# A change to a kernel

A Trainium2 kernel in Tile. Each change is traced through the code before it is run; then its result is given, and at the end why.

## The inputs

From the reference program:

~~~python
kernel_name = 'mk_decoder_postln_d1_seqx_r2_0d2d95'
~~~

The reference program's inputs, by name, type and shape:

~~~text
x: float32 [8, 512, 512]
ctx_1024: float32 [8, 512, 512]
mask_BxS2_bf1: bool [8, 512]
L0_attn_ln_w: float32 [512]
L0_attn_ln_b: float32 [512]
L0_attn_in_proj_w: float32 [512, 2048]
L0_attn_conv_w: float32 [1024, 4]
L0_attn_conv_b: float32 [1024]
L0_attn_x_proj_w: float32 [1024, 64]
L0_attn_dt_proj_w: float32 [32, 1024]
L0_attn_dt_proj_b: float32 [1024]
L0_attn_A_log: float32 [1024, 16]
L0_attn_D_param: float32 [1024]
L0_attn_out_proj_w: float32 [1024, 512]
L0_attn_res_scale: float32 [1]
L0_xattn_Wq: float32 [512, 512]
L0_xattn_bq: float32 [512]
L0_xattn_Wk: float32 [512, 512]
L0_xattn_bk: float32 [512]
L0_xattn_Wv: float32 [512, 512]
L0_xattn_bv: float32 [512]
L0_xattn_Wo: float32 [512, 512]
L0_xattn_bo: float32 [512]
L0_ffn_wg: float32 [32, 512]
L0_ffn_w1: float32 [32, 512, 512]
L0_ffn_w2: float32 [32, 512, 512]
L0_ffn_w3: float32 [32, 512, 512]
L0_ffn_sw1: float32 [512, 512]
L0_ffn_sw2: float32 [512, 512]
L0_ffn_sw3: float32 [512, 512]
~~~

## The kernel

This version passes the check below. Parts that the changes do not touch are left out, as marked.

~~~python
from contextlib import ExitStack
import concourse.bass as bass
import concourse.tile as tile
from concourse import mybir
from concourse.masks import make_identity
F32 = mybir.dt.float32
I32 = mybir.dt.int32
U8 = mybir.dt.uint8
AF = mybir.ActivationFunctionType
ALU = mybir.AluOpType
AX = mybir.AxisListType
PSUM = bass.MemoryType.PSUM
DRAM = bass.MemoryType.DRAM
P = 128
B, S, D = 8, 512, 512
DC = D // P
EPS = 1e-5
LN_EXP = "natural_log_exp_and_others"
DI = 1024
NST = 16
RANK = 32
CC = DI // P
T = 256
NT_ = T // P
NG = 4
HP = P // 2
NPB = 3
NH = 16
HD = 32
SC = S // P
E = 32
K = 4
G = 8
EG = E // G
LG = 4
N = B * S
CAP = int(1.25 * N * K / E)
SLOTS = E * CAP
CJ = CAP // P
HALF = CAP // 2
ROW = D + E + 1
def rsqrt(nc, pool, var, n, name):
# ... lines 43 to 46 left out
    nc.scalar.activation(r, r, AF.Exp, scale=-0.5)
# ... lines 48 to 50 left out
    nc.vector.tensor_scalar(m, m, -0.5, 1.5, ALU.mult, ALU.add)
    o = pool.tile([P, n], F32, tag=f"{name}o")
    nc.vector.tensor_tensor(o, r, m, ALU.mult)
    return o
def layernorm(nc, pool, tiles, outs, name):
    n = len(tiles)
    mv = pool.tile([P, n, 2], F32, tag=f"{name}mv")
    for j, t in enumerate(tiles):
        st = pool.tile([P, 6], F32, tag=f"{name}st")
        nc.vector.bn_stats(st, t)
        nc.vector.bn_aggr(mv[:, j, :], st)
    r = rsqrt(nc, pool, mv[:, :, 1], n, name)
    for j, (t, o) in enumerate(zip(tiles, outs)):
        nc.vector.tensor_scalar(o, t, mv[:, j, 0:1], r[:, j : j + 1], ALU.subtract, ALU.mult)
def layers(ctx, tc, a, x1d, filld, based, xbuf):
    nc = tc.nc
    cp = ctx.enter_context(tc.tile_pool(name="l_const", bufs=1))
    sm = ctx.enter_context(tc.tile_pool(name="l_small", bufs=2))
# ... lines 69 to 75 stand in the diff
    psy = ctx.enter_context(tc.tile_pool(name="l_psy", bufs=1, space=PSUM))
    pss = ctx.enter_context(tc.tile_pool(name="l_pss", bufs=2, space=PSUM))
    pso = ctx.enter_context(tc.tile_pool(name="l_pso", bufs=1, space=PSUM))
    ident = cp.tile([P, P], F32, name="l_ident")
    make_identity(nc, ident)
    twice = cp.tile([P, HP], F32, name="l_twice")
    nc.vector.tensor_tensor(twice, ident[:, 0:HP], ident[:, HP:P], ALU.add)
    def const(name, shape, src):
        t = cp.tile(shape, F32, name=f"l_{name}")
        nc.sync.dma_start(t, src)
# ... lines 86 to 88 left out
    lnw = const("lnw", [P, DC], a["ln_w"])
    lnb = const("lnb", [P, DC], a["ln_b"])
    cw = const("cw", [P, CC, 4], rows(a["conv_w"]))
    cb = const("cb", [P, CC], a["conv_b"])
    w_x = const("w_x", [P, CC, RANK + 2 * NST], rows(a["x_proj_w"]))
    w_dt = const("w_dt", [RANK, DI], a["dt_proj_w"])
    b_dt = const("b_dt", [P, CC], a["dt_proj_b"])
    dpar = const("dpar", [P, CC], a["D_param"])
    rs = const("rs", [P, 1], a["res_scale"].partition_broadcast(P))
    aneg = cp.tile([P, CC, 2, NST // NG, NG // 2], F32, name="l_aneg")
# ... lines 99 to 108 left out
    conv_tail = cp.tile([P, CC, 3], F32, name="l_conv_tail")
    state = cp.tile([P, CC, NST // NG, NG], F32, name="l_state")
    das = [cp.tile([P, NG, T + 1], F32, name=f"l_da{i}") for i in range(2)]
    for da in das:
# ... lines 113 to 117 left out
    bo = const("bo", [P, D], a["bo"].partition_broadcast(P))
# ... lines 119 to 121 left out
    before = cp.tile([P, P], F32, name="l_before")
# ... lines 123 to 139 left out
    first = cp.tile([P, SC, E], F32, name="l_first")
    nc.gpsimd.iota(
        first, pattern=[[0, SC], [CAP, E]], base=-SLOTS, channel_multiplier=0, allow_small_or_imprecise_dtypes=True
    )
    taken = cp.tile([P, SC + 1, E], F32, name="l_taken")
    nc.gpsimd.memset(taken, 0.0)
    qas, kas = [], []
    for i in range(NPB):
        qas.append(cp.tile([P, S], F32, name=f"l_qa{i}"))
        kas.append(cp.tile([P, S], F32, name=f"l_ka{i}"))
        for t in (qas[i], kas[i]):
            for r0 in (HD, 2 * HD + HD):
                nc.gpsimd.memset(t[r0 : r0 + HD], 1.0)
    va = cp.tile([P, SC, NH // 2, 3 * HD], F32, name="l_va")
    nc.gpsimd.memset(va[:, :, :, HD : 2 * HD], 1.0)
    mu8 = p3.tile([P, D], F32, tag="row", name="mu8").bitcast(U8)[0:B, 0:S]
    nc.sync.dma_start(mu8, a["mask"])
    fl = p3.tile([P, D], F32, tag="row", name="fl")
    nc.vector.tensor_copy(fl[0:B, :], mu8)
# ... lines 159 to 165 stand in the diff
    nc.gpsimd.memset(zero, 0.0)
    nc.gpsimd.iota(zero.bitcast(I32)[:, D + E :], pattern=[[0, 1]], base=N, channel_multiplier=1)
    nc.sync.dma_start(based[N : N + P, :], zero[:, 0:D])
    def clear(e):
        nc.sync.dma_start(
            xbuf[e * CAP : (e + 1) * CAP, :].rearrange("(j p) d -> p j d", p=P),
            zero.unsqueeze(1).to_broadcast([P, CJ, ROW]),
        )
    def pieces():
# ... lines 175 to 181 stand in the diff
            order += (outs if i else []) + zs + (xs if i + 1 < n else [])
        order += outs
        got = None
        for src in order + [None]:
            nxt = None
            if src is not None:
                nxt = p2.tile([P, 4 * 2 * P], F32, tag="wm", name="wm").rearrange(
                    "p (c f) -> p c f", c=src.shape[1]
                )
                nc.sync.dma_start(nxt, src)
            if got is not None:
                yield got
            got = nxt
    piece = pieces()
    def load_x(b, t, f):
        f["xt"] = xt = p1.tile([P, NT_, D], F32, tag="xt", name="xt")
        nc.sync.dma_start(xt, a["x"][b, t * T : (t + 1) * T, :].rearrange("(j p) d -> p j d", p=P))
    def norm_x(f):
# ... lines 200 to 218 stand in the diff
        for i in range(2):
            for dc in range(DC):
                nc.tensor.matmul(
                    ps[:, i, :],
                    w[:, dc, i * P : (i + 1) * P],
                    f["xnT"][:, dc, :],
                    start=(dc == 0),
                    stop=(dc == DC - 1),
                )
        return ps
# ... lines 229 to 255 stand in the diff
        tc.keep_in_program_order(nc.scalar.preload_act_table_set(LN_EXP))
    def x_proj(f):
        psd = psm.tile([P, 2, T], F32, tag="mm", name="ps_d")
        for c in range(CC):
# ... lines 260 to 269 stand in the diff
            t = bcp.tile([P, NG // 2, T], F32, tag="bc", name="bc")
            for r in range(2):
                n0 = r0 + r * NG // 2
                nc.sync.dma_start(
                    t[r * HP : (r + 1) * HP], f["scr"][n0 : n0 + NG // 2, :].partition_broadcast(HP)
                )
            got.append(t.unsqueeze(1).to_broadcast([P, 2, NG // 2, T]))
# ... lines 277 to 315 stand in the diff
        else:
# ... lines 317 to 323 stand in the diff
        if t < S // T - 1:
            nc.vector.tensor_copy(last, h[:, :, T : T + 1])
        return h
    def collect(c, g, h, bc, py):
        steps = h.rearrange("p (j m) t -> p j m t", j=2)[:, :, :, 1:]
        nc.vector.tensor_tensor(steps, steps, bc[1], ALU.mult)
        for m in range(NG // 2):
            for j in range(2):
                s = (g, m, c % 2)
                nc.tensor.matmul(
                    py[j * HP : (j + 1) * HP, c % 2, :],
                    twice,
                    h[:, j * 2 + m, 1:],
                    start=(s == (0, 0, 0)),
                    stop=(s == (NST // NG - 1, NG // 2 - 1, 1)),
                )
    def gated(q, f, py):
        xs, zs = f["xs"].pop(q), f["zs"]
        for i in range(2):
            c = 2 * q + i
            nc.vector.scalar_tensor_tensor(
                xs[:, i, :], xs[:, i, :], dpar[:, c : c + 1], py[:, i, :], ALU.mult, ALU.add
# ... lines 346 to 373 stand in the diff
        nc.sync.dma_start(w, rows(a[name]))
    def new(shape, name):
# ... lines 376 to 388 stand in the diff
        nc.vector.tensor_tensor(sc, pl, wide(m1, [E]), ALU.subtract)
        nc.scalar.activation(sc, sc, AF.Exp)
        nc.vector.tensor_reduce(m1, sc, AX.X, ALU.add)
        nc.vector.reciprocal(m1, m1)
        nc.vector.tensor_tensor(sc, sc, wide(m1, [E]), ALU.mult)
        gs = new([G], "g_gs")
        nc.vector.tensor_reduce(gs.unsqueeze(3), sc.rearrange("p j (g e) -> p j g e", g=G), AX.X, ALU.max)
        rank = new([G], "g_rank")
        for j in range(SC):
            other = gs[:, j : j + 1, :].to_broadcast([P, G, G])
            own = gs[:, j, :].unsqueeze(2).to_broadcast([P, G, G])
            eq = gm.tile([P, G, G], F32, tag="g_eq", name="g_eq")
            nc.vector.tensor_tensor(eq, other, own, ALU.is_equal)
            nc.vector.tensor_tensor(eq, eq, lower, ALU.mult)
            gt = gm.tile([P, G, G], F32, tag="g_gt", name="g_gt")
            nc.vector.tensor_tensor(gt, other, own, ALU.is_gt)
            nc.vector.tensor_tensor(gt, gt, eq, ALU.add)
            nc.vector.tensor_reduce(rank[:, j, :].unsqueeze(2), gt, AX.X, ALU.add)
        nc.vector.tensor_scalar(rank, rank, float(LG), None, ALU.is_lt)
        kept = rank.unsqueeze(3).to_broadcast([P, SC, G, EG])
        work = new([E], "g_work")
# ... lines 410 to 413 left out
        picked = []
        w = new([K], "g_w")
        for k in range(K):
# ... lines 417 to 421 left out
            nc.vector.tensor_tensor(oh, oh, early, ALU.mult)
            m2 = new([1], "g_m2")
            nc.vector.tensor_reduce(m2, oh, AX.X, ALU.max)
            nc.vector.tensor_tensor(oh, early, wide(m2, [E]), ALU.is_equal)
            if k < K - 1:
                nc.vector.scalar_tensor_tensor(work, oh, -4.0, work, ALU.mult, ALU.add)
            picked.append(oh)
        ws = new([1], "g_ws")
        nc.vector.tensor_reduce(ws, w, AX.X, ALU.add)
        nc.vector.tensor_scalar(ws, ws, 1e-9, None, ALU.add)
        nc.vector.reciprocal(ws, ws)
        any_ = new([E], "g_any")
        nc.vector.tensor_tensor(any_, picked[0], picked[1], ALU.add)
        nc.vector.tensor_tensor(any_, any_, picked[2], ALU.add)
        nc.vector.tensor_tensor(any_, any_, picked[3], ALU.add)
        nc.vector.tensor_tensor(sc, sc, any_, ALU.mult)
        nc.vector.tensor_tensor(x2t[:, :, D : D + E], sc, wide(ws, [E]), ALU.mult)
# ... lines 439 to 459 stand in the diff
        ds_ = new([K], "g_ds")
        for k in range(K):
            nc.vector.tensor_tensor(picked[k], picked[k], pos, ALU.mult)
            nc.vector.tensor_reduce(ds_[:, :, k : k + 1], picked[k], AX.X, ALU.add)
        dest = gm.tile([P, SC, K], I32, tag="g_dest", name="dest")
        nc.vector.tensor_scalar(dest, ds_, float(SLOTS), None, ALU.add)
        for j in range(SC):
            for k in range(K):
                put = nc.gpsimd.indirect_dma_start(
                    out=xbuf,
                    out_offset=bass.IndirectOffsetOnAxis(ap=dest[:, j, k : k + 1], axis=0),
                    in_=x2t[:, j, :],
                    in_offset=None,
                    bounds_check=SLOTS - 1,
                    oob_is_err=False,
                )
                tc.declare_no_dep(put.ins, group="slots", reason="other slots")
                tc.add_to_no_dep_group("slots", put.ins)
    def units(b):
# ... lines 479 to 485 stand in the diff
            st["cT"] = cT = quad("s2", "cT")
            nc.sync.dma_start(cT, rows(a["ctx"][b]))
            st["mk"] = mk = p1.tile([P, S], U8, tag="mk", name="mk")
# ... lines 489 to 506 stand in the diff
                nc.tensor.matmul(ps, lhs(dc), rhs(dc), start=(dc == 0), stop=(dc == DC - 1))
            return ps
        def values(pc):
            if pc == 0:
# ... lines 511 to 538 stand in the diff
            for j in range(2):
                r0, r1 = (i % 2) * 2 * HD + j * HD, j * 2 * HD
                nc.sync.dma_start(qa[r1 : r1 + HD, :], st["qT"][r0 : r0 + HD, i // 2, :])
                nc.sync.dma_start(ka[r1 : r1 + HD, :], st["kT"][r0 : r0 + HD, i // 2, :])
                nc.sync.dma_start(ka[r1 + HD : r1 + HD + 1, :], filld[b : b + 1, :])
        def maximum(i, lt):
            qa, ka = st[i]
            if lt == 0:
                st["mx", i] = p2.tile([P, SC, 2], F32, tag="mx", name="mx")
            ps = pss.tile([P, 2, S], F32, tag="sc", name="ps_s")
# ... lines 549 to 573 stand in the diff
                if i == 0:
                    st["attT"] = quad("s2", "attT")
            po, eT = st["po"], st.pop(("eT", i, kc))
            for j in range(2):
                nc.tensor.matmul(
                    po[j * 2 * HD : (j + 1) * 2 * HD, :],
                    va[:, kc, i, j * HD : (j + 2) * HD],
                    eT[:, j, :],
                    start=(kc == 0),
                    stop=(kc == SC - 1),
# ... lines 584 to 599 stand in the diff
            nc.scalar.activation(r, total, AF.Ln)
            nc.scalar.activation(r, r, AF.Exp, scale=-1.0)
            nc.vector.tensor_tensor(total, total, r, ALU.mult)
            nc.vector.scalar_tensor_tensor(total, total, -2.0, r, ALU.add, ALU.mult)
            nc.vector.scalar_tensor_tensor(
                attT[:, oc, :], attT[:, oc, :], -1.0, total, ALU.mult, ALU.mult
            )
        def output(lt):
# ... lines 608 to 622 stand in the diff
                st["x2T"] = quad("s4", "x2T")
# ... lines 624 to 630 stand in the diff
                st["hT"] = quad("s3", "hT")
            if name == "sw3" and ic == 0:
# ... lines 633 to 661 stand in the diff
        late = []
        def max_at(m):
            if late:
                add(0.4, negate, late.pop())
            if m < pairs * SC:
                add(0.9, maximum, m // SC, m % SC)
                if m % SC == SC - 1:
                    late.append(m // SC)
        for m in range(ahead):
            max_at(m)
        add(0, load, "sw1")
        for n in range(pairs * SC + 4):
            i, k = n // SC, n % SC
            if k == 0 and i + 2 < pairs:
                add(0, spread, i + 2)
            max_at(n + ahead)
            if i < pairs:
                add(0.9, weigh, i, k)
# ... lines 680 to 703 stand in the diff
    psb = psm.tile([P, D], F32, tag="mm", name="ps_bo")
    for dc in range(DC):
        nc.vector.tensor_copy(rep[:, dc * P : (dc + 1) * P], bv[:, dc : dc + 1].to_broadcast([P, P]))
        nc.tensor.matmul(
            psb, rep[:, dc * P : (dc + 1) * P], loaded["Wo"][:, dc, :], start=(dc == 0), stop=(dc == DC - 1)
        )
# ... lines 710 to 735 stand in the diff
                if (q, g) != (CC // 2 - 1, NST // NG - 1):
# ... lines 737 to 743 stand in the diff
                    gated(q - 1, f, py)
# ... lines 745 to 795 stand in the diff
    wp = ctx.enter_context(tc.tile_pool(name="e_w", bufs=2))
    p2 = ctx.enter_context(tc.tile_pool(name="e_p2", bufs=2))
    psh = ctx.enter_context(tc.tile_pool(name="e_psh", bufs=4, space=PSUM))
    pst = ctx.enter_context(tc.tile_pool(name="e_pst", bufs=2, space=PSUM))
    pso = ctx.enter_context(tc.tile_pool(name="e_pso", bufs=2, space=PSUM))
    ident = cp.tile([P, P], F32, name="e_ident")
    make_identity(nc, ident)
    def load(e):
        got = []
        xe = p2.tile([P, CJ, ROW], F32, tag="xe", name="xe")
        nc.sync.dma_start(xe, xbuf[e * CAP : (e + 1) * CAP, :].rearrange("(j p) d -> p j d", p=P))
        got.append(xe)
        for n in ("w1", "w3", "w2"):
            w = wp.tile([P, DC, D], F32, tag=n, name=n)
            nc.sync.dma_start(w, a[n][e].rearrange("(c p) f -> p c f", p=P))
            got.append(w)
        return got
    nxt = load(0)
    for e in range(E):
# ... lines 815 to 817 left out
        for j in range(CJ):
            ps = pst.tile([P, D], F32, tag="tr", name="ps_t")
# ... lines 820 to 822 left out
        hT = p2.tile([P, DC, CAP], F32, tag="hT", name="hT")
        for ic in range(DC):
# ... lines 825 to 838 left out
        for j in range(CJ):
            po = pso.tile([P, D], F32, tag="po", name="po")
# ... lines 841 to 854 left out
def finish(ctx, tc, based, out):
    nc = tc.nc
    sm = ctx.enter_context(tc.tile_pool(name="c_small", bufs=4))
    pp = ctx.enter_context(tc.tile_pool(name="c_p", bufs=4))
    tc.keep_in_program_order(nc.scalar.preload_act_table_set(LN_EXP))
    for i in range(B):
        rows = slice(i * S, (i + 1) * S)
        acc = pp.tile([P, SC, D], F32, tag="acc", name="acc")
# ... lines 863 to 866 left out
def program(tc, a, out):
    nc = tc.nc
    with tc.tile_pool(name="dram", bufs=1, space=DRAM) as dram:
        x1d = dram.tile([N, D], F32, name="x1d")
        filld = dram.tile([B, S], F32, name="filld")
        based = dram.tile([N + P, D], F32, name="based")
# ... lines 873 to 880 left out
def kernel(**inputs):
# ... lines 882 to 894 left out
    arrays, args = {}, {}
    for name, v in inputs.items():
# ... lines 897 to 899 left out
        args[short] = nc.dram_tensor(f"in_{short}", v.shape, mybir.dt.from_np(v.dtype), kind="ExternalInput").ap()
# ... lines 901 to 905 left out
~~~

## The check

Each version is built for the chip and then run in the instruction-level simulator with its race detector on. The run must end, and the outputs must be finite and agree with the reference within bounds. A version can fail by a data race, a semaphore race, a deadlock, NaN or inf, wrong values, a read of memory that it has not written, or a refusal by the build. The simulator fills memory that was never written with NaN and refuses most reads of bytes that still belong to an earlier tile. Tile gives a tile its slot at its first write; tiles of one tag take their slots in the order in which the code first writes them, while other ready work may be reordered; a deadlock over slots is found when the kernel is built.

## Change 1, to the kernel above

~~~diff
--- before.py
+++ after.py
@@ -69,7 +69,7 @@
     gm = ctx.enter_context(tc.tile_pool(name="l_gate", bufs=1))
     p1 = ctx.enter_context(tc.tile_pool(name="l_p1", bufs=1))
     p2 = ctx.enter_context(tc.tile_pool(name="l_p2", bufs=2))
-    p3 = ctx.enter_context(tc.tile_pool(name="l_p3", bufs=3))
+    p3 = ctx.enter_context(tc.tile_pool(name="l_p3", bufs=2))
     bcp = ctx.enter_context(tc.tile_pool(name="l_bc", bufs=4))
     dp = ctx.enter_context(tc.tile_pool(name="l_dram", bufs=2, space=DRAM))
     psm = ctx.enter_context(tc.tile_pool(name="l_psm", bufs=2, space=PSUM))
@@ -159,7 +159,7 @@
     nc.vector.tensor_scalar(fl[0:B, :], fl[0:B, :], -1.0, 1e8, ALU.add, ALU.mult)
     nc.sync.dma_start(filld, fl[0:B, :])
     def big(tag, name):
-        return p1.tile([P, SC * ROW], F32, tag=tag, name=name)
+        return p1.tile([P, SC * (ROW if tag == "s1" else D)], F32, tag=tag, name=name)
     def quad(tag, name):
         return big(tag, name)[:, 0 : DC * S].rearrange("p (c t) -> p c t", c=DC)
     zero = big("s3", "zero")[:, 0:ROW]
@@ -175,7 +175,7 @@
         w_in, w_out = rows(a["in_proj_w"]), rows(a["out_proj_w"])
         xs = [w_in[:, :, 2 * q * P : 2 * (q + 1) * P] for q in range(CC // 2)]
         zs = [w_in[:, :, DI + 2 * q * P : DI + 2 * (q + 1) * P] for q in range(CC // 2)]
-        outs = [w_out[:, 2 * q : 2 * q + 2, :] for q in range(CC // 2)]
+        outs = [w_out[:, 2 * q : 2 * q + 2, :] for q in range(CC // 2)] * NT_
         n = B * (S // T)
         order = list(xs)
         for i in range(n):
@@ -200,19 +200,22 @@
         xt = f["xt"]
         xs = [xt[:, j, :] for j in range(NT_)]
         layernorm(nc, sm, xs, xs, "ln1")
-    def flip_x(f):
-        xn = f["xt"]
-        f["xnT"] = xnT = p1.tile([P, DC, T], F32, tag="xnT", name="xnT")
-        f["xs"] = {}
-        for q in range(DC // 2):
-            ps = psm.tile([P, 2, T], F32, tag="mm", name="ps_t")
+    def flip_x(q, f):
+        if q == 0:
+            f["xnT"], f["xs"] = p1.tile([P, DC, T], F32, tag="xnT", name="xnT"), {}
+        xn, xnT = f["xt"], f["xnT"]
+        ps = psm.tile([P, 2, T], F32, tag="mm", name="ps_t")
+        for i in range(2):
+            dc = 2 * q + i
+            for j in range(NT_):
+                nc.tensor.transpose(ps[:, i, j * P : (j + 1) * P], xn[:, j, dc * P : (dc + 1) * P], ident)
+        def scaled():
             for i in range(2):
                 dc = 2 * q + i
-                for j in range(NT_):
-                    nc.tensor.transpose(ps[:, i, j * P : (j + 1) * P], xn[:, j, dc * P : (dc + 1) * P], ident)
                 nc.scalar.activation(
                     xnT[:, dc, :], ps[:, i, :], AF.Identity, bias=lnb[:, dc : dc + 1], scale=lnw[:, dc : dc + 1]
                 )
+        return scaled
     def project(f, name):
         w = next(piece)
         ps = psm.tile([P, 2, T], F32, tag="mm", name=name)
@@ -229,27 +232,35 @@
     def convolve(t, q, f):
         c0 = 2 * q
         ps = project(f, "ps_x")
-        xp = p1.tile([P, 2, T + 3], F32, tag="xp", name="xp")
-        if t == 0:
-            nc.gpsimd.memset(xp[:, :, 0:3], 0.0)
-        else:
-            nc.gpsimd.tensor_copy(xp[:, :, 0:3], conv_tail[:, c0 : c0 + 2, :])
-        nc.scalar.copy(xp[:, :, 3:], ps)
-        if t < S // T - 1:
-            nc.gpsimd.tensor_copy(conv_tail[:, c0 : c0 + 2, :], xp[:, :, T : T + 3])
-        f["xs"][q] = xs = p2.tile([P, 2, T], F32, tag="xs", name="xs", bufs=6)
-        for i in range(2):
-            c = c0 + i
-            acc = xs[:, i, :]
-            nc.scalar.activation(acc, xp[:, i, 0:T], AF.Identity, bias=cb[:, c : c + 1], scale=cw[:, c, 0:1])
-            for k in range(1, 4):
-                nc.vector.scalar_tensor_tensor(
-                    acc, xp[:, i, k : k + T], cw[:, c, k : k + 1], acc, ALU.mult, ALU.add
-                )
+        def first_tap():
+            xp = p1.tile([P, 2, T + 3], F32, tag="xp", name="xp")
+            if t == 0:
+                nc.gpsimd.memset(xp[:, :, 0:3], 0.0)
+            else:
+                nc.gpsimd.tensor_copy(xp[:, :, 0:3], conv_tail[:, c0 : c0 + 2, :])
+            nc.scalar.copy(xp[:, :, 3:], ps)
+            if t < S // T - 1:
+                nc.gpsimd.tensor_copy(conv_tail[:, c0 : c0 + 2, :], xp[:, :, T : T + 3])
+            f["xs"][q] = xs = p2.tile([P, 2, T], F32, tag="xs", name="xs", bufs=6)
+            for i in range(2):
+                c = c0 + i
+                nc.scalar.activation(
+                    xs[:, i, :], xp[:, i, 0:T], AF.Identity, bias=cb[:, c : c + 1], scale=cw[:, c, 0:1]
+                )
+            def other_taps():
+                for i in range(2):
+                    acc = xs[:, i, :]
+                    for k in range(1, 4):
+                        nc.vector.scalar_tensor_tensor(
+                            acc, xp[:, i, k : k + T], cw[:, c0 + i, k : k + 1], acc, ALU.mult, ALU.add
+                        )
+            return other_taps
+        return first_tap
     def gate_x(q, f):
         if q == 0:
             f["zs"] = p1.tile([P, CC, T], F32, tag="zs", name="zs")
-        nc.scalar.copy(f["zs"][:, 2 * q : 2 * q + 2, :], project(f, "ps_z"))
+        ps = project(f, "ps_z")
+        return lambda: nc.scalar.copy(f["zs"][:, 2 * q : 2 * q + 2, :], ps) and None
     def silu(*tiles):
         for v in tiles:
             tc.keep_in_program_order(nc.scalar.activation(v, v, AF.Silu))
@@ -260,10 +271,12 @@
             nc.tensor.matmul(
                 psd[0:64, 0, :], w_x[:, c, :], f["xs"][c // 2][:, c % 2, :], start=(c == 0), stop=(c == CC - 1)
             )
-        f["xd"] = xd = p1.tile([64, T], F32, tag="xd", name="xd")
-        nc.scalar.copy(xd, psd[0:64, 0, :])
-        f["scr"] = scr = dp.tile([2 * NST, T], F32, tag="scr", name="scr")
-        nc.sync.dma_start(scr, xd[RANK : RANK + 2 * NST, :])
+        def spill():
+            f["xd"] = xd = p1.tile([64, T], F32, tag="xd", name="xd")
+            nc.scalar.copy(xd, psd[0:64, 0, :])
+            f["scr"] = scr = dp.tile([2 * NST, T], F32, tag="scr", name="scr")
+            nc.sync.dma_start(scr, xd[RANK : RANK + 2 * NST, :])
+        return spill
     def bcast(f, g):
         got = []
         for r0 in (g * NG, NST + g * NG):
@@ -277,39 +290,43 @@
         return got
     def prepare(q, f):
         ps = psm.tile([P, 2, T], F32, tag="mm", name="ps_dt")
-        u = p1.tile([P, 2, T], F32, tag="u", name="u")
-        dt = p1.tile([P, 2, T], F32, tag="dt", name="dt")
         for i in range(2):
             c = 2 * q + i
             nc.tensor.matmul(
                 ps[:, i, :], w_dt[:, c * P : (c + 1) * P], f["xd"][0:RANK, :], start=True, stop=True
             )
-            nc.scalar.activation(u[:, i, :], ps[:, i, :], AF.Abs, bias=b_dt[:, c : c + 1])
-            nc.scalar.activation(dt[:, i, :], ps[:, i, :], AF.Relu, bias=b_dt[:, c : c + 1])
-        nc.scalar.activation(u, u, AF.Exp, scale=-1.0)
-        l = p1.tile([P, 2, T], F32, tag="l", name="l")
-        nc.scalar.activation(l, u, AF.Ln, bias=1.0)
-        w = dtx = p1.tile([P, 2, T], F32, tag="dtx", name="dtx")
-        nc.scalar.activation(w, u, AF.Identity, bias=1.0)
-        nc.vector.scalar_tensor_tensor(w, w, -1.0, u, ALU.add, ALU.subtract)
-        nc.vector.tensor_tensor(l, l, w, ALU.subtract)
-        nc.vector.tensor_tensor(dt, dt, l, ALU.add)
-        nc.vector.tensor_tensor(dtx, dt, f["xs"][q], ALU.mult)
-        got = []
-        for src in (dt, dtx):
-            to = p2.tile([P, 2, 2, T], F32, tag=f"both{len(got)}", name="both")
-            for r in range(2):
-                for j in range(2):
-                    nc.sync.dma_start(to[r * HP : (r + 1) * HP, :, j, :], src[j * HP : (j + 1) * HP])
-            got.append(to)
-        return got
-    def scan(t, c, g, ready, bc, da):
-        i = c % 2
-        dt, dtx = ready
-        last = state[:, c, g].unsqueeze(2)
+        def exponentials():
+            u = p1.tile([P, 2, T], F32, tag="u", name="u")
+            dt = p1.tile([P, 2, T], F32, tag="dt", name="dt")
+            for i in range(2):
+                c = 2 * q + i
+                nc.scalar.activation(u[:, i, :], ps[:, i, :], AF.Abs, bias=b_dt[:, c : c + 1])
+                nc.scalar.activation(dt[:, i, :], ps[:, i, :], AF.Relu, bias=b_dt[:, c : c + 1])
+            nc.scalar.activation(u, u, AF.Exp, scale=-1.0)
+            l = p1.tile([P, 2, T], F32, tag="l", name="l")
+            nc.scalar.activation(l, u, AF.Ln, bias=1.0)
+            w = dtx = p1.tile([P, 2, T], F32, tag="dtx", name="dtx")
+            nc.scalar.activation(w, u, AF.Identity, bias=1.0)
+            def both():
+                nc.vector.scalar_tensor_tensor(w, w, -1.0, u, ALU.add, ALU.subtract)
+                nc.vector.tensor_tensor(l, l, w, ALU.subtract)
+                nc.vector.tensor_tensor(dt, dt, l, ALU.add)
+                nc.vector.tensor_tensor(dtx, dt, f["xs"][q], ALU.mult)
+                f["ready", q] = []
+                for src in (dt, dtx):
+                    to = p2.tile([P, 2, 2, T], F32, tag=f"both{len(f['ready', q])}", name="both")
+                    for r in range(2):
+                        for j in range(2):
+                            nc.sync.dma_start(to[r * HP : (r + 1) * HP, :, j, :], src[j * HP : (j + 1) * HP])
+                    f["ready", q].append(to)
+            return both
+        return exponentials
+    def decays(c, g, dt, da):
         for n in range(NG):
             j, m = n // 2, n % 2
-            nc.scalar.activation(da[:, n, 1:], dt[:, i, j, :], AF.Exp, scale=aneg[:, c, j, g, m : m + 1])
+            nc.scalar.activation(da[:, n, 1:], dt[:, c % 2, j, :], AF.Exp, scale=aneg[:, c, j, g, m : m + 1])
+    def scan(t, c, g, dtx, bc, da):
+        last = state[:, c, g].unsqueeze(2)
         h = p3.tile([P, NG, T + 1], F32, tag="h", name="h", bufs=4)
         if t == 0:
             nc.gpsimd.memset(h[:, :, 0:1], 0.0)
@@ -317,7 +334,7 @@
             nc.gpsimd.tensor_copy(h[:, :, 0:1], last)
         steps = h.rearrange("p (j m) t -> p j m t", j=2)[:, :, :, 1:]
         nc.vector.tensor_tensor(
-            steps, dtx[:, i].unsqueeze(2).to_broadcast([P, 2, NG // 2, T]), bc[0], ALU.mult
+            steps, dtx[:, c % 2].unsqueeze(2).to_broadcast([P, 2, NG // 2, T]), bc[0], ALU.mult
         )
         flat = h.rearrange("p n t -> p (n t)")
         nc.vector.tensor_tensor_scan(flat, da.rearrange("p n t -> p (n t)"), flat, 0.0, ALU.mult, ALU.add)
@@ -346,28 +363,30 @@
             )
         pair = slice(2 * q, 2 * q + 2)
         nc.vector.tensor_tensor(zs[:, pair, :], zs[:, pair, :], xs, ALU.mult)
-    def back(b, t, f):
-        yg = f["zs"]
-        o = p1.tile([P, NT_, D], F32, tag="xt", name="o")
-        outs = [o[:, j, :] for j in range(NT_)]
-        pos = [psm.tile([P, D], F32, tag="mm", name="po") for j in range(NT_)]
+    def back(j, b, t, f):
+        if j == 0:
+            f["o"] = p1.tile([P, NT_, D], F32, tag="xt", name="o")
+        yg, o = f["zs"], f["o"]
+        ps = psm.tile([P, D], F32, tag="mm", name="po")
         for q in range(CC // 2):
             w = next(piece)
-            for j in range(NT_):
-                for i in range(2):
-                    c = 2 * q + i
-                    nc.tensor.matmul(
-                        pos[j], yg[:, c, j * P : (j + 1) * P], w[:, i, :], start=(c == 0), stop=(c == CC - 1)
-                    )
-        for j in range(NT_):
-            x = p3.tile([P, D], F32, tag="row", name="xj")
-            nc.sync.dma_start(x, a["x"][b, t * T + j * P : t * T + (j + 1) * P, :])
-            nc.scalar.mul(x, x, 2.0)
-            nc.vector.scalar_tensor_tensor(outs[j], pos[j], rs, x, ALU.mult, ALU.add)
-        layernorm(nc, sm, outs, outs, "ln2")
-        for j in range(NT_):
-            r0 = b * S + t * T + j * P
-            nc.sync.dma_start(x1d[r0 : r0 + P, :], outs[j])
+            for i in range(2):
+                c = 2 * q + i
+                nc.tensor.matmul(
+                    ps, yg[:, c, j * P : (j + 1) * P], w[:, i, :], start=(c == 0), stop=(c == CC - 1)
+                )
+        x = p3.tile([P, D], F32, tag="xj", name="xj", bufs=1)
+        nc.sync.dma_start(x, a["x"][b, t * T + j * P : t * T + (j + 1) * P, :])
+        nc.scalar.mul(x, x, 2.0)
+        def norm():
+            nc.vector.scalar_tensor_tensor(o[:, j, :], ps, rs, x, ALU.mult, ALU.add)
+            if j < NT_ - 1:
+                return
+            outs = [o[:, i, :] for i in range(NT_)]
+            layernorm(nc, sm, outs, outs, "ln2")
+            r0 = b * S + t * T
+            nc.sync.dma_start(x1d[r0 : r0 + T, :].rearrange("(j p) d -> p j d", p=P), o)
+        return norm
     loaded = {}
     def load(name):
         loaded[name] = w = p2.tile([P, DC, D], F32, tag="wa", name="wa")
@@ -376,13 +395,15 @@
         return gm.tile([P, SC, *shape], F32, tag=name, name=name)
     def wide(t, shape):
         return t.to_broadcast([P, SC, *shape])
-    def pick(b, x2t, x2T):
+    def pick(b, x2t, x2T, st):
         pl = psm.tile([P, SC, E], F32, tag="mm", name="ps_l")
         for j in range(SC):
             for dc in range(DC):
                 nc.tensor.matmul(
                     pl[:, j, :], x2T[:, dc, j * P : (j + 1) * P], wg[:, dc, :], start=(dc == 0), stop=(dc == DC - 1)
                 )
+        return lambda: choose(b, x2t, pl, st)
+    def choose(b, x2t, pl, st):
         m1 = new([1], "g_m1")
         nc.vector.tensor_reduce(m1, pl, AX.X, ALU.max)
         sc = new([E], "g_sc")
@@ -439,21 +460,23 @@
         nc.gpsimd.iota(
             x2t.bitcast(I32)[:, :, D + E :], pattern=[[P, SC], [0, 1]], base=b * S, channel_multiplier=1
         )
-        return picked, any_
+        st["picked"] = picked, any_
     def place(x2t, picked, any_):
         flat = any_.rearrange("p j e -> p (j e)")
-        pb = psm.tile([P, SC * E], F32, tag="mm", name="ps_b")
+        pbn = psm.tile([P, 2, SC * E], F32, tag="mm", name="ps_b")
+        pb, pn = pbn[:, 0, :], pbn[:, 1, :]
         nc.tensor.matmul(pb, before, flat, start=True, stop=True)
-        pn = psm.tile([P, SC * E], F32, tag="mm", name="ps_n")
         nc.tensor.matmul(pn, ones, flat, start=True, stop=True)
+        return lambda: scatter(x2t, picked, pb, pn)
+    def scatter(x2t, picked, pb, pn):
         for j in range(SC):
             nc.vector.tensor_tensor(taken[:, j + 1, :], taken[:, j, :], pn[:, j * E : (j + 1) * E], ALU.add)
-        pos = new([E], "g_pos")
+        pos = new([E], "g_sc")
         nc.vector.tensor_tensor(
             pos, pb.rearrange("p (j e) -> p j e", j=SC), taken[:, 0:SC, :], ALU.add
         )
         nc.vector.tensor_copy(taken[:, 0, :], taken[:, SC, :])
-        fits = new([E], "g_fits")
+        fits = new([E], "g_work")
         nc.vector.tensor_scalar(fits, pos, float(CAP), None, ALU.is_lt)
         nc.vector.tensor_tensor(pos, pos, first, ALU.add)
         nc.vector.tensor_tensor(pos, pos, fits, ALU.mult)
@@ -479,7 +502,7 @@
         st = {}
         todo = []
         def unit(weight):
-            return lambda fn: todo.append((weight, fn))
+            return lambda fn: todo.append((weight, fn, False))
         @unit(0)
         def _():
             load("Wv")
@@ -489,18 +512,16 @@
             nc.sync.dma_start(mk, a["mask"][b : b + 1, :].to_broadcast([P, S]))
             st["x1T"] = quad("s1", "x1T")
         def fetch(j):
-            st["xr"] = xr = p3.tile([P, D], F32, tag="row", name="xr")
+            st["xr", j] = xr = p2.tile([P, D], F32, tag="xr", name="xr")
             nc.sync.dma_start(xr, x1d[b * S + j * P : b * S + (j + 1) * P, :])
         def flip(j):
-            if j == 0:
-                fetch(0)
-            xr = st["xr"]
+            xr = st.pop(("xr", j))
             if j + 1 < SC:
                 fetch(j + 1)
             ps = psm.tile([P, DC, P], F32, tag="mm", name="ps_tr")
             for dc in range(DC):
                 nc.tensor.transpose(ps[:, dc, :], xr[:, dc * P : (dc + 1) * P], ident)
-            nc.scalar.copy(st["x1T"][:, :, j * P : (j + 1) * P], ps)
+            return lambda: nc.scalar.copy(st["x1T"][:, :, j * P : (j + 1) * P], ps) and None
         def dense(lhs, rhs):
             ps = psm.tile([P, S], F32, tag="mm", name="ps_p")
             for dc in range(DC):
@@ -511,28 +532,28 @@
                 load("Wk")
             w, cT = loaded["Wv"], st["cT"]
             ps = dense(lambda dc: cT[:, dc, pc * P : (pc + 1) * P], lambda dc: w[:, dc, :])
-            nc.scalar.copy(
+            return lambda: nc.scalar.copy(
                 va[:, pc].rearrange("p i (j d) -> p i j d", d=HD)[:, :, 0:3:2, :],
                 ps.rearrange("p (i j d) -> p i j d", j=2, d=HD),
-            )
+            ) and None
         def keys(oc):
             if oc == 0:
                 load("Wq")
                 st["kT"] = quad("s4", "kT")
             w, cT = loaded["Wk"], st["cT"]
             ps = dense(lambda dc: w[:, dc, oc * P : (oc + 1) * P], lambda dc: cT[:, dc, :])
-            nc.vector.scalar_tensor_tensor(
+            return lambda: nc.vector.scalar_tensor_tensor(
                 st["kT"][:, oc, :], ps, bk[:, oc : oc + 1], st["mk"], ALU.add, ALU.mult
-            )
+            ) and None
         def queries(oc):
             if oc == 0:
                 load("Wo")
                 st["qT"] = quad("s3", "qT")
             w, x1T = loaded["Wq"], st["x1T"]
             ps = dense(lambda dc: w[:, dc, oc * P : (oc + 1) * P], lambda dc: x1T[:, dc, :])
-            nc.scalar.activation(
+            return lambda: nc.scalar.activation(
                 st["qT"][:, oc, :], ps, AF.Identity, bias=bq[:, oc : oc + 1], scale=HD**-0.5
-            )
+            ) and None
         def spread(i):
             n = (b * NH // 2 + i) % NPB
             st[i] = qa, ka = qas[n], kas[n]
@@ -549,25 +570,30 @@
             for j in range(2):
                 r = slice(j * 2 * HD, j * 2 * HD + HD + 1)
                 nc.tensor.matmul(ps[:, j, :], qa[r, lt * P : (lt + 1) * P], ka[r, :], start=True, stop=True)
-            nc.vector.tensor_reduce(st["mx", i][:, lt, :].unsqueeze(2), ps, AX.X, ALU.max)
+            mx = st["mx", i]
+            return lambda: nc.vector.tensor_reduce(mx[:, lt, :].unsqueeze(2), ps, AX.X, ALU.max) and None
         def negate(i):
             mx = st.pop(("mx", i))
             pm = psm.tile([P, S], F32, tag="mm", name="ps_m")
             for lt in range(SC):
                 nc.tensor.transpose(pm[0:2, lt * P : (lt + 1) * P], mx[:, lt, :], ident)
-            nm = p3.tile([P, D], F32, tag="row", name="nm")
-            nc.scalar.mul(nm[0:2, :], pm[0:2, :], -1.0)
-            for j in range(2):
-                r0 = j * 2 * HD + HD + 1
-                nc.sync.dma_start(st[i][0][r0 : r0 + 1, :], nm[j : j + 1, :])
+            def put():
+                nm = p3.tile([P, D], F32, tag="row", name="nm")
+                nc.scalar.mul(nm[0:2, :], pm[0:2, :], -1.0)
+                for j in range(2):
+                    r0 = j * 2 * HD + HD + 1
+                    nc.sync.dma_start(st[i][0][r0 : r0 + 1, :], nm[j : j + 1, :])
+            return put
         def weigh(i, kc):
             qa, ka = st[i]
             ps = pss.tile([P, 2, S], F32, tag="sc", name="ps_t")
             for j in range(2):
                 r = slice(j * 2 * HD, j * 2 * HD + HD + 2)
                 nc.tensor.matmul(ps[:, j, :], ka[r, kc * P : (kc + 1) * P], qa[r, :], start=True, stop=True)
-            st["eT", i, kc] = eT = p2.tile([P, 2, S], F32, tag="eT", name="eT")
-            nc.scalar.activation(eT, ps, AF.Exp)
+            def exponentials():
+                st["eT", i, kc] = eT = p2.tile([P, 2, S], F32, tag="eT", name="eT")
+                nc.scalar.activation(eT, ps, AF.Exp)
+            return exponentials
         def gather(i, kc):
             if kc == 0:
                 st["po"] = pso.tile([P, S], F32, tag="po", name="po")
@@ -584,16 +610,18 @@
                 )
             if kc < SC - 1:
                 return
-            raw = p3.tile([P, D], F32, tag="row", name="raw")
-            nc.scalar.copy(raw, po)
-            if i % 2 == 0:
-                st["total"] = p1.tile([P, S], F32, tag="total", name="total")
-            attT, total, oc = st["attT"], st["total"], i // 2
-            for j in range(2):
-                r0, r1 = (0, HD) if j == 0 else (3 * HD, 2 * HD)
-                to = slice((i % 2) * 2 * HD + j * HD, (i % 2) * 2 * HD + (j + 1) * HD)
-                nc.sync.dma_start(attT[to, oc, :], raw[r0 : r0 + HD, :])
-                nc.sync.dma_start(total[to, :], raw[r1 : r1 + HD, :])
+            def split():
+                raw = p3.tile([P, D], F32, tag="row", name="raw")
+                nc.scalar.copy(raw, po)
+                if i % 2 == 0:
+                    st["total"] = p1.tile([P, S], F32, tag="total", name="total")
+                attT, total, oc = st["attT"], st["total"], i // 2
+                for j in range(2):
+                    r0, r1 = (0, HD) if j == 0 else (3 * HD, 2 * HD)
+                    to = slice((i % 2) * 2 * HD + j * HD, (i % 2) * 2 * HD + (j + 1) * HD)
+                    nc.sync.dma_start(attT[to, oc, :], raw[r0 : r0 + HD, :])
+                    nc.sync.dma_start(total[to, :], raw[r1 : r1 + HD, :])
+            return split
         def divide(oc):
             attT, total = st["attT"], st["total"]
             r = p3.tile([P, D], F32, tag="row", name="r")
@@ -608,15 +636,17 @@
             if lt == 0:
                 st["x2t"] = big("s1", "x2t").rearrange("p (j r) -> p j r", j=SC)
                 st["x2"] = [st["x2t"][:, j, 0:D] for j in range(SC)]
-            xr = st["xr"]
+            xr = st.pop(("xr", lt))
             if lt + 1 < SC:
                 fetch(lt + 1)
             w, attT = loaded["Wo"], st["attT"]
             pp = dense(lambda dc: attT[:, dc, lt * P : (lt + 1) * P], lambda dc: w[:, dc, :])
-            nc.vector.tensor_tensor(xr, pp, xr, ALU.add)
-            nc.vector.tensor_tensor(st["x2"][lt], xr, bo, ALU.add)
-            if lt == SC - 1:
-                layernorm(nc, sm, st["x2"], st["x2"], "ln3")
+            def add_up():
+                nc.vector.tensor_tensor(xr, pp, xr, ALU.add)
+                nc.vector.tensor_tensor(st["x2"][lt], xr, bo, ALU.add)
+                if lt == SC - 1:
+                    layernorm(nc, sm, st["x2"], st["x2"], "ln3")
+            return add_up
         def flip2(j):
             if j == 0:
                 load("sw3")
@@ -624,7 +654,7 @@
             ps = psm.tile([P, DC, P], F32, tag="mm", name="ps_tr")
             for dc in range(DC):
                 nc.tensor.transpose(ps[:, dc, :], st["x2"][j][:, dc * P : (dc + 1) * P], ident)
-            nc.scalar.copy(st["x2T"][:, :, j * P : (j + 1) * P], ps)
+            return lambda: nc.scalar.copy(st["x2T"][:, :, j * P : (j + 1) * P], ps) and None
         def hidden(name, ic):
             x2T = st["x2T"]
             if name == "sw1" and ic == 0:
@@ -633,29 +663,35 @@
                 load("sw2")
             w, hT = loaded[name], st["hT"]
             ps = dense(lambda dc: w[:, dc, ic * P : (ic + 1) * P], lambda dc: x2T[:, dc, :])
-            if name == "sw3":
-                nc.vector.tensor_tensor(hT[:, ic, :], hT[:, ic, :], ps, ALU.mult)
-                return
-            nc.scalar.copy(hT[:, ic, :], ps)
-            if ic == DC - 1:
-                silu(hT)
+            def use():
+                if name == "sw3":
+                    nc.vector.tensor_tensor(hT[:, ic, :], hT[:, ic, :], ps, ALU.mult)
+                    return
+                nc.scalar.copy(hT[:, ic, :], ps)
+                if ic == DC - 1:
+                    silu(hT)
+            return use
         def shared(j):
             w, hT = loaded["sw2"], st["hT"]
             pz = dense(lambda dc: hT[:, dc, j * P : (j + 1) * P], lambda dc: w[:, dc, :])
-            z = p3.tile([P, D], F32, tag="row", name="z")
-            nc.vector.tensor_tensor(z, pz, st["x2"][j], ALU.add)
-            r0 = b * S + j * P
-            nc.sync.dma_start(based[r0 : r0 + P, :], z)
-        def add(weight, fn, *args):
-            todo.append((weight, lambda: fn(*args)))
-        for j in range(SC):
-            add(0.5, flip, j)
+            def out():
+                z = p3.tile([P, D], F32, tag="row", name="z")
+                nc.vector.tensor_tensor(z, pz, st["x2"][j], ALU.add)
+                r0 = b * S + j * P
+                nc.sync.dma_start(based[r0 : r0 + P, :], z)
+            return out
+        def add(weight, fn, *args, dry=False):
+            todo.append((weight, lambda: fn(*args), dry))
         for j in range(SC):
             add(3.4, values, j)
         for j in range(DC):
             add(3.4, keys, j)
+            if j == 2:
+                add(0, fetch, 0)
+        for j in range(SC):
+            add(0.5, flip, j)
         for j in range(DC):
-            add(3.4, queries, j)
+            add(3.4, queries, j, dry=(j == 0))
         add(0, spread, 0)
         add(0, spread, 1)
         pairs, ahead = NH // 2, SC + 2
@@ -680,24 +716,22 @@
             if 0 < n <= pairs * SC:
                 add(0.9, gather, (n - 1) // SC, (n - 1) % SC)
             if n > 3 and (n - 3) % (2 * SC) == 0:
-                add(0, divide, (n - 3) // (2 * SC) - 1)
+                add(0, divide, (n - 3) // (2 * SC) - 1, dry=(n > pairs * SC))
         add(0, fetch, 0)
         for lt in range(SC):
             add(3.4, output, lt)
         for j in range(SC):
-            add(0.5, flip2, j)
-        def first_gate():
-            st["picked"] = pick(b, st["x2t"], st["x2T"])
+            add(0.5, flip2, j, dry=(j == 0))
         for ic in range(DC):
-            add(3.4, hidden, "sw1", ic)
+            add(3.4, hidden, "sw1", ic, dry=(ic == 0))
             if ic == 0:
-                add(1.5, first_gate)
+                add(1.5, lambda: pick(b, st["x2t"], st["x2T"], st))
         for ic in range(DC):
             add(3.4, hidden, "sw3", ic)
             if ic == (2 if b == B - 1 else 3):
                 add(0.5, lambda: place(st["x2t"], *st["picked"]))
         for j in range(SC):
-            add(3.4, shared, j)
+            add(3.4, shared, j, dry=(j == 0))
         return todo
     load("Wo")
     rep = p3.tile([P, D], F32, tag="row", name="rep")
@@ -710,26 +744,46 @@
     nc.vector.tensor_tensor(bo, bo, psb, ALU.add)
     chunks = [(b, t) for b in range(B) for t in range(S // T)]
     steps = [(q, g, i) for q in range(CC // 2) for g in range(NST // NG) for i in range(2)]
+    left = []
+    def settle():
+        got = [part() for part in left]
+        left[:] = [x for x in got if x]
+    def dry():
+        while left:
+            settle()
+    def do(fn, *args, first=False):
+        if first:
+            dry()
+        rest = fn(*args)
+        settle()
+        if rest:
+            left.append(rest)
+    def work(k):
+        front = 6.9 if k in (1, 2) else 3.4 if 3 <= k < 7 or k in (12, 15, 18, 21, 24) else 1.0 if k in (11, 26) else 0.0
+        return 1.2 + front
     f = {}
     load_x(0, 0, f)
     norm_x(f)
-    flip_x(f)
+    for q in range(DC // 2):
+        do(flip_x, q, f)
     for q in range(CC // 2):
-        convolve(0, q, f)
+        do(convolve, 0, q, f, first=(q == 0))
+    dry()
     silu(*f["xs"].values())
-    x_proj(f)
-    bc, ready, n = bcast(f, 0), prepare(0, f), 0
+    do(x_proj, f)
+    dry()
+    do(prepare, 0, f)
+    dry()
+    bc, n = bcast(f, 0), 0
+    decays(0, 0, f["ready", 0][0], das[0])
     old, side = None, []
-    def work(k):
-        front = 13.7 if k == 1 else 3.4 if 2 <= k < 6 or k in (11, 14, 17, 20, 25) else 1.0 if k == 10 else 0.0
-        return 1.2 + front
     for i, (b, t) in enumerate(chunks):
         nf = {}
         after = chunks[i + 1] if i + 1 < len(chunks) else None
         if t == 0 and b:
             side, spent = units(b - 1), 0.0
             own = [work(k) for k in range(len(steps))] * 2
-            whole = sum(own) + sum(w for w, _ in side)
+            whole = sum(own) + sum(x[0] for x in side)
         py = None
         for k, (q, g, ci) in enumerate(steps):
             if ci == 0:
@@ -737,7 +791,10 @@
                     bcn = bcast(f, (g + 1) % (NST // NG))
                 else:
                     bcn = bcast(nf, 0) if after else None
-            h = scan(t, 2 * q + ci, g, ready, bc, das[n % 2])
+            if k + 1 < len(steps) or after:
+                nq, ng, ni = steps[(k + 1) % len(steps)]
+                decays(2 * nq + ni, ng, (f if k + 1 < len(steps) else nf)["ready", nq][0], das[(n + 1) % 2])
+            h = scan(t, 2 * q + ci, g, f["ready", q][1], bc, das[n % 2])
             n += 1
             if k % 8 == 0:
                 if k:
@@ -745,51 +802,57 @@
                 elif old:
                     gated(CC // 2 - 1, old[2], old[3])
                 py = psy.tile([P, 2, T], F32, tag="py", name="py")
+            if k in (1, 2) and old:
+                do(back, k - 1, *old[:3])
+            if 3 <= k < 7:
+                do(gate_x, k - 3, f)
+            if k == 7:
+                dry()
+                silu(f["zs"])
+            if k % 8 == 2:
+                if q + 1 < CC // 2:
+                    do(prepare, q + 1, f)
+                elif after:
+                    do(prepare, 0, nf)
+            if after:
+                if k == 5:
+                    load_x(*after, nf)
+                if k == 9:
+                    norm_x(nf)
+                if k == 11:
+                    for j in range(DC // 2):
+                        do(flip_x, j, nf)
+                if k in (12, 15, 18, 21):
+                    do(convolve, after[1], (k - 12) // 3, nf, first=(k == 12))
+                if k == 23:
+                    dry()
+                    silu(*nf["xs"].values())
+                if k == 24:
+                    do(x_proj, nf)
+            if side and (k >= 5 or t):
+                at = t * len(steps) + k + 1
+                while side and spent + sum(own[:at]) <= whole * at / len(own):
+                    w, fn, alone = side.pop(0)
+                    spent += w
+                    do(fn, first=alone)
+            settle()
             collect(2 * q + ci, g, h, bc, py)
             if ci == 1:
                 bc = bcn
-            if k % 8 == 4:
-                if q + 1 < CC // 2:
-                    nxt_ready = prepare(q + 1, f)
-                elif after:
-                    nxt_ready = prepare(0, nf)
-            if k % 8 == 7:
-                ready = nxt_ready
-            if k == 1 and old:
-                back(*old[:3])
-            if 2 <= k < 6:
-                gate_x(k - 2, f)
-            if k == 6:
-                silu(f["zs"])
-            if after:
-                if k == 6:
-                    load_x(*after, nf)
-                if k == 8:
-                    norm_x(nf)
-                if k == 10:
-                    flip_x(nf)
-                if k in (11, 14, 17, 20):
-                    convolve(after[1], (k - 11) // 3, nf)
-                if k == 24:
-                    silu(*nf["xs"].values())
-                if k == 25:
-                    x_proj(nf)
-            if side and (k >= 4 or t):
-                at = t * len(steps) + k + 1
-                while side and spent + sum(own[:at]) <= whole * at / len(own):
-                    w, fn = side.pop(0)
-                    spent += w
-                    fn()
             if i < 2 and k % 2:
                 clear(i * E // 2 + k // 2)
         while t and side:
-            side.pop(0)[1]()
+            _, fn, alone = side.pop(0)
+            do(fn, first=alone)
         old = (b, t, f, py)
         f = nf
     gated(CC // 2 - 1, old[2], old[3])
-    back(*old[:3])
-    for _, fn in units(B - 1):
-        fn()
+    for j in range(NT_):
+        do(back, j, *old[:3])
+    dry()
+    for _, fn, alone in units(B - 1):
+        do(fn, first=alone)
+    dry()
 def experts(ctx, tc, a, xbuf, based):
     nc = tc.nc
     cp = ctx.enter_context(tc.tile_pool(name="e_const", bufs=1))
~~~

### Trace

1. Hunks in diff order.
 - `l_p3` drops to `bufs=2`. `big` sizes only `s1` by `ROW`, the others by `D`.
 - `outs` is repeated `NT_` times in the weight stream (tag `wm`).
 - `flip_x`, `convolve`, `gate_x`, `x_proj` and `prepare` now return closures that drain their `mm` PSUM tile later. `decays` is split out of `scan`.
 - `back` takes one `j`, with tag `xj` at `bufs=1`.
 - `pick`/`place` are split into `choose`/`scatter`. `pb` and `pn` share one bank; `pos` and `fits` reuse tags `g_sc` and `g_work`.
 - `units`: `xr` moves to `p2`. Almost every PSUM consumer becomes a closure, and some `add` calls gain `dry=True`.
 - The driver gains `left`, `settle`, `dry`, `do`, new `work` weights and new `k` positions.

2. Sizes. `zero` needs 545 floats and an `s3` tile has 4*512 = 2048. `quad` needs DC*S = 2048, which fits `s2`, `s3` and `s4`. `x2t` needs 4*545 and uses `s1`. `mu8` and `fl` together take both `row` slots, and later `row` tiles live briefly. SBUF shrinks for `row` and the quads, while `xr` and `xj` add three 2 KiB tiles. PSUM: `psm` 2 banks, `psy` 1, `pss` 2*2, `pso` 1, which is 8.

3. Does the weight stream match? The first `xs` feeds four convolutions. Then each chunk consumes 8 `outs` (two `back` calls of 4; none in the first chunk), 4 `zs` at k=3..6, and 4 `xs` at k=12, 15, 18, 21 (none in the last chunk). The order `outs*2, zs, xs` agrees, and the tail consumes the last 8.

4. Can two `mm` slots deadlock? `do` runs `fn` (new tile), then `settle()` drains the previous closure, then appends. Only a first-level closure reads PSUM, so at most one undrained tile exists when the next is written. Each function writes one `mm` tile; `place` now merges its two. The count holds.

5. Shared bank in `place`: the `pn` matmul with `start=True` clears the bits that `pb` set. By the Trainium skill's PSUM page this clears bits and not data, and `pb` is finished in one matmul, so its values stay.

6. Chunk pipeline. `x_proj` is at k=24; its `spill` runs by the end-of-step `settle()`, so `f["xd"]` exists for `prepare(0, nf)` at k=26. `exponentials` follows by the end of 26 and `both` by 27. `decays` for the next chunk reads `nf["ready", 0]` at k=31. Within a chunk `prepare` at k=2 gives `ready` by k=3, and it is read at k=7. `das[(n + 1) % 2]` was last read by scan n-1, which is already issued. `xs` has 6 slots: the third new tile (k=18) takes the slot freed by `gated(0)` at k=8, and the fourth (k=21) the one freed by `gated(1)` at k=16. `silu` at k=7 and k=23 comes after `dry()`.

7. `xj` with one slot: in the tail, `do(back, 1)` writes `xj` before `norm` of j=0 is issued by `settle()`. That `norm` reads only `ps`, `rs` and the first `xj` and writes `o`, on VectorE, so nothing it needs waits on the new tile. No cycle appears.

8. Deferred producers in `units`. The rule from `do` is that unit u+1's direct instructions are emitted before unit u's closure, unless `first` is set or a step's `settle()` lies between. Adjacent pairs:
 - `flip(3)`, `queries(0)`: marked dry.
 - `queries(3)`, `spread(0)`: spread reads `qT[..., 0, :]`, drained earlier.
 - `weigh(n)`, `gather(n-1)`: gather pops the previous `eT`, already made.
 - the last `gather`, `divide(3)`: dry at n=35.
 - `output(3)`, `flip2(0)`, and `flip2(3)`, `hidden("sw1", 0)`: dry. `shared(0)`: dry.
 - `maximum(i, 3)`, `negate(i)`: `add(0.4, negate, late.pop())` has no `dry`.

9. Is that last pair ever adjacent? In the main attention loop `max_at(m)` is followed by `weigh` and `gather` before the next `max_at`, so the reduce is settled. In the prologue, `for m in range(ahead): max_at(m)` with ahead = 6, m=3 adds `maximum(0, 3)`, and m=4 immediately adds `negate(0)`. They are adjacent once per batch.

10. Does a `settle()` fall between them for batches 0..6? Side weights total 190.8 and `own` is 84.8 per chunk, so whole = 360.4 and each step allows 5.631. `maximum(0, 3)` pops at spent = 42.8 + 2.7 = 45.5. At k=17 the allowance less own is 101.36 - 56.8 = 44.56, too small. At k=18 it is 106.99 - 61.4 = 45.59, so it pops; spent becomes 46.4 and the loop stops. `negate(0)` starts at k=19, after the end-of-step `settle()`. These batches are saved by the pacing.

11. Batch 7 runs in `for _, fn, alone in units(B - 1): do(fn, first=alone)`, with no pacing and no step `settle()`. By hand: `do(maximum(0, 3))` emits matmuls, settles reduce lt=2, and leaves the reduce for lt=3 in `left`. `do(negate(0))` then runs its body first: `nc.tensor.transpose(pm[0:2, lt * P : (lt + 1) * P], mx[:, lt, :], ident)` for lt=0..3. Only after that does `settle()` emit `tensor_reduce(mx[:, 3, :]...)`. The transpose at lt=3 therefore precedes the only write of `mx[:, 3, :]` in traced order. Tile sees write-after-read there, and keeps the read first.

12. What lies in those bytes? `mx` is a `p2` tag with 2 slots and 8 tiles per batch, so this tile takes the slot that held an `mx` of batch 6, pair 6. The new tile took the slot at its lt=0 reduce; columns of lt=3 still carry the earlier tile's values. A stale maximum would merely shift the softmax exponent and largely cancel, so numbers might even survive, but the simulator refuses most reads of bytes that still belong to an earlier tile.

13. Remaining places: `choose` sets `st["picked"]` long before `place` reads it, and `g_sc` is finished by then. `fetch` uses per-`j` keys with two `xr` slots.

14. Forecast: one certain fault, the read of `mx[:, 3, :]` before its reduce in the unpaced last batch. It is met on every schedule, and comes out as a read of another tile's data. The stale values alone would hardly show as wrong output.

Verdict before the run: it reads memory that it has not written, or goes out of bounds (chance of passing: 6 in 100).

### Result

The version passed the check.

## Why change 1 passed

A near version read memory that it had not written, or went out of bounds:

~~~text
RuntimeError: Attempt to read data for sbuf tensor total_4247 (id: 605) accessed memory that's potentially conflicting with
  - total_3970 (line 617, 
~~~

From that version to this one:

~~~diff
--- before.py
+++ after.py
@@ -717,5 +717,5 @@
                 add(0.9, gather, (n - 1) // SC, (n - 1) % SC)
             if n > 3 and (n - 3) % (2 * SC) == 0:
-                add(0, divide, (n - 3) // (2 * SC) - 1)
+                add(0, divide, (n - 3) // (2 * SC) - 1, dry=(n > pairs * SC))
         add(0, fetch, 0)
         for lt in range(SC):
~~~

The place most easily broken is the last `divide`. `gather(7, 3)` is queued at n=32 and nothing at n=33 or 34, so `divide(3)` at n=35 follows it directly.

By the code, `do` calls `fn(*args)` before `settle()`. Without a flush, `divide` would therefore read all of `total` before `split` emits the DMAs for odd pair 7. Pair 6 had written only rows 0 to 63 of that tile. Pacing does not separate the two: 131.5 is spent, the allowance at k=16 of the second chunk is 135.5, and both units pop in one `while`.

`add(0, divide, (n - 3) // (2 * SC) - 1, dry=(n > pairs * SC))` is true only at n=35 and drains `left` first. The near version lacked just that argument. Its message, a read of `total_4247` conflicting with `total_3970`, fits this, likely in batch 0 against the one-slot tile of oc=2. Earlier divides have units between.

The `maximum(0, 3)`, `negate(0)` inversion remains in the unpaced last batch. The check did not object. A stale row maximum scales numerator and `total` alike and likely cancels. Why the simulator did not refuse that read is not shown.

On a chip. No chip run of this version is shown, and a pass in the simulator leaves that open.

The trace in hindsight. Step 14 failed. The order found in step 11 stands in the passing version: `do` emits the transposes of `mx[:, lt, :]` before the last `tensor_reduce`. Step 14 assumed that this read would certainly be refused, while the rule stated in the check is that most reads of bytes that still belong to an earlier tile are refused. The run did not refuse it, and the word "most" in the check's text leaves room for that.

Step 12 itself noted that a stale maximum would "largely cancel", which pointed to finite, correct output if the read was not refused; the word "most" in the check's text should have pulled down the certainty that it would be. Nothing printed shows the refusal missing, so only confidence could have been corrected beforehand.

Step 8 rightly called the last `gather`, `divide(3)` pair dry, but did not work out that pacing puts both in one step, which makes that argument essential. The counts 190.8, 84.8 and 360.4 in step 10 are right.

To carry over. When PSUM or DMA consumers become deferred closures, list each adjacent pair of units where the second reads directly what the first's closure writes, and find the flush or the pacing between them. The simulator refuses most reads of an earlier tile's bytes, but not all: only where such a read is not refused can a stale value that later cancels in the arithmetic still pass; a refused read fails whether or not the value would cancel.
